# A change to a kernel

A Trainium2 kernel in raw Bass for eight cores. Each change is traced through the code before it is run; then its result is given, and at the end why.

## The inputs

The reference program's inputs, by name, type and shape, before any split over the cores:

~~~text
L0_attn_x: float32 [8, 1024, 256]
L0_attn_Wq_down: float32 [256, 1024]
L0_attn_Wk_down: float32 [256, 1024]
L0_attn_Wv_down: float32 [256, 1024]
L0_attn_Wq_up_c: float32 [64, 8]
L0_attn_Wq_up_e: float32 [64, 8]
L0_attn_Wk_up_c: float32 [64, 8]
L0_attn_Wk_up_e: float32 [64, 8]
L0_attn_Wv_up: float32 [64, 16]
L0_attn_Wc: float32 [256, 256]
L0_ffn_Win: float32 [256, 64]
L0_ffn_bin_: float32 [64]
L0_ffn_W1: float32 [64, 16]
L0_ffn_b1: float32 [64, 16]
L0_ffn_W2: float32 [64, 16]
L0_ffn_b2: float32 [64]
L0_ffn_Wout: float32 [64, 256]
L0_ffn_bout: float32 [256]
L0_c: float32 [8, 256]
L0_wmod: float32 [256, 1536]
L1_attn_W_in: float32 [1024, 256]
L1_attn_conv_w: float32 [512, 4]
L1_attn_conv_b: float32 [512]
L1_attn_A_log: float32 [16]
L1_attn_D: float32 [512]
L1_attn_W_x: float32 [96, 512]
L1_attn_W_dt: float32 [512, 64]
L1_attn_b_dt: float32 [512]
L1_attn_W_out: float32 [256, 512]
L1_ffn_W_exp: float32 [256, 1024]
L1_ffn_b_exp: float32 [1024]
L1_ffn_up_weights: float32 [10, 512, 2, 2]
L1_ffn_up_bias: float32 [1024]
L1_ffn_down_weights: float32 [10, 512, 2, 2]
L1_ffn_W_con: float32 [1024, 256]
L1_ffn_b_con: float32 [256]
L1_ffn_down_bias: float32 [256]
L1_c: float32 [8, 256]
L1_wmod: float32 [256, 1536]
~~~

## The kernel

This version passes the check below. Parts that the changes do not touch are left out, as marked.

~~~python
from contextlib import ExitStack
import concourse.bass as bass
from concourse import mybir
P = 128
ALU = mybir.AluOpType
ACT = mybir.ActivationFunctionType
F32 = mybir.dt.float32
BF16 = mybir.dt.bfloat16
I32 = mybir.dt.int32
AX_X = mybir.AxisListType.X
MASKED = -1e30
LN_EPS = 1e-5
HALF = 512
DONE = 10 ** 6
class Count:
    def __init__(self, sem, per, unit=1):
        self.sem, self.per, self.unit, self.made = sem, per, unit, 0
    def step(self, ins):
        self.made += 1
        ins.then_inc(self.sem, self.unit)
    def at(self, n):
        return n * self.unit
class After:
    def __init__(self, count, before):
        self.sem, self.step, self.count, self.before = count.sem, count.step, count, before
    def at(self, n):
        return self.count.at(self.before + n)
def adaln_kernel(nc, t):
    T, C = t["out"].shape
    H, L, DH, DE = 16, 64, 16, 8
    NT, CT, NH = T // P, C // P, T // HALF
    SCALE = float(DH) ** -0.5
    M, J = 64, 16
    DI, TAPS = t["L1_attn_conv_w"].shape
    R = t["L1_attn_W_dtT"].shape[0]
    S = t["L1_attn_A_log"].shape[0]
    DTL = DI // P
    F = t["L1_ffn_W_expT"].shape[0]
    FT = F // P
    LOW, HIGH = P.bit_length() - 1, FT.bit_length() - 1
    LOW_W = sum(FT * 2 ** (lv + 1) for lv in range(LOW))
    PIECES = 3
    PIECE_OF = ((0, 0, 0, 1, 1, 2), (0, 1, 2, 0, 1, 0))
    KROWS = len(PIECE_OF[0]) * DH
    NEAR = KROWS + PIECES
    HG = 4
    UNITS = [(g, half) for g in range(H // HG - 2) for half in range(NH)]
    UNITS += [(g, half) for half in range(NH) for g in range(H // HG - 2, H // HG)]
    BLOCKS = [(g * HG + h, q, k) for g, half in UNITS for q in range(half * NT // NH, (half + 1) * NT // NH)
              for k in range(q + 1) for h in range(HG)]
    PER_CHUNK = 8
    CHUNKS = len(BLOCKS) // PER_CHUNK
    SPARTS = [(h, q, a, min(a + HALF, (q + 1) * P)) for h in range(H) for q in range(NT)
# ... lines 54 to 56 left out
    MAXES, LAG = len(SPARTS) * HG // H, 2
    MAX_PER_STEP, LEAD = 4, 15
    MAX_STEPS = MAXES // MAX_PER_STEP
    STEPS = LEAD + CHUNKS + LAG + 1
    UP_TURNS = H // HG * (MAX_STEPS + 2)
    V_STEP, V_BANKS, UP_STEPS = 0, (4, 5), (10, 12, 14, 16)
    MADE, SSM_LOADS = 8, 9
    J_PE = J - 6
    HRING, URING, ABANKS, OUT_BANKS = 7, 4, (4, 6), (4, 5)
    SCALED, TURN_BANKS, SUM_BANKS = (4,), (0, 1, 2), (3,)
    Z_BANKS, Z_PLACE, Z_STEP = ((2, 3), (0, 1)), 90, 4
    XR = R + 2 * S
    TH, QU = NT // NH, HALF // 2
    FRONT, DBANKS, DOWN_BANKS = ((6, 7), (0, 1)), (4, 5), (2, 3)
    LN_BANKS = {1: FRONT, 2: FRONT, 3: ((0, 1), (6, 7))}
    X_BANK, XD_AT = 5, 58
    XR_BANKS = (FRONT[0], (1, 3))
    FRONT_STEP, RATE, LATE = LEAD + half_ends[-3] + LAG + 3, 2.20, 55
    GIVES_WAY = ((0, 0, 1), (51, 53, 2.0), (64, 86, 2.0), (70, 96, 1.5), (84, 117, 2.5))
    DOWN_PLACE = LATE + 1
    MAX_BANKS = (6, 7, 0, 1, 2, 3)
    def max_bank(n):
        return MAX_BANKS[n % len(MAX_BANKS)] if n < MAXES else MAX_BANKS[n % 2]
    with ExitStack() as ctx:
        def sb(name, shape, dt=F32):
            return ctx.enter_context(nc.sbuf_tensor(name, shape, dt))
        sems = {}
        def ev(name):
            if name not in sems:
                sems[name] = ctx.enter_context(nc.semaphore(name))
            return sems[name]
        counts = []
        def count(name, per, unit=1):
            counts.append((name, Count(ev(name), per, unit)))
            return counts[-1][1]
        PS = ctx.enter_context(nc.psum_tensor("PS", [P, 8, 512], F32))
# ... lines 93 to 128 left out
        X = sb("X", [P, NT, C])
# ... lines 130 to 136 left out
        n_rest = sb("n_rest", [HG * NT, P])
        n_pieces = sb("n_pieces", [HG * NT, PIECES, P], BF16)
        recip = sb("recip", [P, 2, NT])
        c_t = sb("c_t", [P, NT, S])
# ... lines 141 to 152 left out
        ARENA = 25856
        arena = sb("arena", [P, ARENA])
        def part(at, cols, dt=F32, rows=P):
            words = cols if dt == F32 else cols // 2
            assert at + words <= ARENA, (at, words)
            v = arena[0:rows, at:at + words]
            return v if dt == F32 else v.bitcast(dt)
        at = 0
# ... lines 161 to 165 left out
        def flat(tile):
            return tile[:, :, :].rearrange("p a n -> p (a n)")
# ... lines 168 to 170 left out
        MOD_ROWS = ((0, 3), (1, 0), (1, 3))
# ... lines 172 to 179 left out
        V_COLS = NT * H * (DH + 1)
        v_flat = part(16384, V_COLS + 16)
        v_aug = v_flat[:, 0:V_COLS].rearrange("p (i h d) -> p i h d", i=NT, h=H)
        P_AT, P_RING = 16384 + V_COLS + 16, 4
        rope_e, rope_r, qk_rest, pieces = [], [], [], []
        for at in (8192, P_AT):
            rope_e.append(part(at, T))
            rope_r.append(part(at + T, T))
            qk_rest.append(part(at + 2 * T, 2 * T).rearrange("p (e t) -> p e t", e=2))
            pieces.append(part(at + 4 * T, PIECES * 2 * T, BF16).rearrange("p (n e t) -> p n e t", n=PIECES, e=2))
        pT = [part(P_AT + i * PER_CHUNK * P, PER_CHUNK * P) for i in range(P_RING)]
        y_at = part(P_AT + P_RING * PER_CHUNK * P, NT * C).rearrange("p (i c) -> p i c", i=NT)
# ... lines 192 to 197 left out
        at = T * (HRING + 2)
# ... lines 199 to 214 left out
        def qk_psum_c(m):
            return PS[:, (0, 6)[m]:(0, 6)[m] + 2, :].rearrange("p a n -> p (a n)")
        def half_tiles(h):
            return slice(h * NT // NH, (h + 1) * NT // NH)
        def tokens(x, h):
            return x.rearrange("(i p) c -> p i c", p=P)[:, half_tiles(h), :]
        def dram(name, shape, dt=F32):
            return nc.dram_tensor(name, shape, dt, kind="Internal").ap()
        b_d = dram("b_d", (S, T))
        ones_d = dram("ones_d", (P, 384), BF16)
        x_loaded = [count(f"x_loaded_{h}", 1, 16) for h in range(NH)]
        x_stored = [count(f"x_stored_{n}", 1, 16) for n in range(NT // 2)]
        own = {"dve": count("dve_own", None), "pool": count("pool_own", None)}
        norm_ready = count("norm_ready", 1)
        xn_even = count("xn_even", NT // 2)
        xn_odd = count("xn_odd", NT // 2)
        hT_psum = count("hT_psum", NT)
        hT_ready = count("hT_ready", CT * NH)
        qk_psum = count("qk_psum", 6)
        qk_e_read = count("qk_e_read", 2)
        qk_r_read = count("qk_r_read", 2)
        v_psum = count("v_psum", NT)
        v_ready = count("v_ready", NT)
        roped = count("roped", 2)
        piece1 = count("piece1", 4)
        rest1 = count("rest1", 4)
        piece2 = count("piece2", 4)
        piece3 = count("piece3", 4)
        stacks_in = count("stacks_in", 4 * len(PIECE_OF[0]) + 1, 16)
        smax_psum = count("smax_psum", len(SPARTS))
        smax_read = count("smax_read", len(SPARTS))
        negm_ready = count("negm_ready", H // HG)
        negm_T = count("negm_T", H // HG)
        negm_split = count("negm_split", H // HG)
        negm_in = count("negm_in", PIECES * H // HG, 16)
        s_psum = count("s_psum", CHUNKS)
        p_ready = count("p_ready", CHUNKS)
        pv_done = count("pv_done", CHUNKS)
        oT_ready = count("oT_ready", NH * H // HG)
        o_psum = count("o_psum", NH * H // HG)
        o_read = count("o_read", NH * H // HG)
        gated = count("gated", 3)
        w_con_ready = count("w_con_ready", FT // 2)
        x_biased1 = count("x_biased1", NH)
        res_psum = count("res_psum", 2 * NT)
        x_added = count("x_added", 2 * NT)
        def halves(name, per):
            return [count(f"{name}_{h}", per) for h in range(NH)]
        def in_a_row(name, per):
            c = count(name, NH * per)
            return [After(c, h * per) for h in range(NH)]
        yT_psum, yT_ready = in_a_row("yT_psum", CT), in_a_row("yT_ready", CT)
        proj_psum, proj_added = in_a_row("proj_psum", 2), in_a_row("proj_added", 2)
        s0_psum, s0_ready = in_a_row("s0_psum", 1), in_a_row("s0_ready", 1)
# ... lines 269 to 278 left out
        NORMS = ((1, 0), (2, 0), (1, 1), (2, 1), (3, 0), (3, 1))
        def by_norm(name, per):
            c = count(name, len(NORMS) * per)
            return {n: [After(c, NORMS.index((n, h)) * per) for h in range(NH)] for n in (1, 2, 3)}
# ... lines 283 to 301 left out
        last_of = {
            "ln_a0": [(hT_ready, CT * NH)],
            "qkv": [(piece3, 4)],
            "attend": [],
        }
        def begins(eng, name):
            names = list(last_of)
            for c, n in last_of[names[names.index(name) - 1]]:
                eng.wait_ge(c.sem, c.at(n))
        def whole(bank):
            return PS[:, bank, :]
        def pair(bank):
            return PS[:, bank, :].rearrange("p (i c) -> p i c", i=2)
        def half_cols(h):
            return slice(h * HALF, (h + 1) * HALF)
        def due(parts):
            return [[next(steps), steps] for steps in parts]
        def advance(parts, until):
            while True:
                first = min(parts, key=lambda part: part[0])
                if first[0] > until:
                    return
                first[0] = next(first[1], DONE)
        def place(h, p):
            if h:
                return LATE + p
            first, at, rate = [way for way in GIVES_WAY if p >= way[0]][-1]
            return at + rate * (p - first)
        def at_step(st):
            return RATE * (st - FRONT_STEP)
        def own_step(engine, eng, ins):
            o = own[engine]
            o.step(ins)
            eng.wait_ge(o.sem, o.at(o.made))
        ROWS = len(PIECE_OF[0])
        def stack_piece(queue, m, n, e):
            stack = (q_st, k_st)[m]
            for i in range(ROWS):
                if PIECE_OF[m][i] == n:
                    rows = slice(ROWS * e + i, KROWS, 2 * ROWS)
                    stacks_in.step(queue.dma_start(stack[rows], pieces[m][:, n, e, :]))
        block = ctx.enter_context(nc.Block())
        @block.sync
        def _(sp):
            sp.dma_start(cT[:, :, :].rearrange("p l k -> p (l k)"), t["cT"]).then_inc(ev("c_loaded"), 16)
            for k in range(CT):
                sp.dma_start(wmod[0][k][:, 0:2 * C], t["L0_wmod"][k * P:(k + 1) * P, 0:2 * C]).then_inc(
                    ev("mod_a_loads"), 16)
            for h in range(NH):
                x_loaded[h].step(sp.dma_start(x_in[:, half_tiles(h), :], tokens(t["x"], h)))
            for m, n in enumerate("qkv"):
                sp.dma_start(wT[m], t[f"W{n}T"].rearrange("(k p) c -> p k c", p=P)).then_inc(
                    ev(f"{n}_loads"), 16)
            sp.dma_start(cos[:, :], t["cos"]).then_inc(ev("rope_loads"), 16)
            sp.dma_start(sin[:, :], t["sin"]).then_inc(ev("rope_loads"), 16)
            for k in range(CT):
                sp.dma_start(wmod[0][k][:, 2 * C:], t["L0_wmod"][k * P:(k + 1) * P, 2 * C:]).then_inc(ev("mod_loads"), 16)
                sp.dma_start(wmod[1][k], t["L1_wmod"][k * P:(k + 1) * P, :]).then_inc(ev("mod_loads"), 16)
            sp.wait_ge(ev("ones_row_set"), 1)
            sp.dma_start(ones_d, ones_row).then_inc(ev("ones_out"), 16)
            def load(name, dst, src):
                sp.dma_start(dst, src).then_inc(ev(name), 16)
            def by_rows(name):
                return t[name].rearrange("(k p) n -> p k n", p=P)
            load("attn_loads", w_c[:, :, :], by_rows("L0_attn_Wc"))
            load("ffn0_loads", w_in0[:, :, :], by_rows("L0_ffn_Win"))
            load("ffn0_loads", ffn0_rows[:, :], t["ffn0_rows"])
            load("ffn0_loads", bias_out0[:, :], t["L0_ffn_bout"].partition_broadcast(P))
            sp.wait_ge(ev("ones_out"), 16)
            def wait(c, n):
                sp.wait_ge(c.sem, c.at(n))
            wait(piece3, 1)
            for n in range(PIECES):
                stack_piece(sp, 0, n, 0)
            wait(stacks_in, 2 * ROWS)
            stacks_in.step(sp.dma_start(k_st[KROWS:NEAR].rearrange("n h t -> n (h t)"),
                                        ones_d.rearrange("a c -> (a c)").rearrange("(n x) -> n x", n=PIECES)))
            wait(piece3, 3)
            for n in range(PIECES):
                stack_piece(sp, 1, n, 0)
            sp.wait_ge(ev("mod_b_ready"), 2)
            sp.wait_ge(ev("mod_done"), 1)
            load("up_loads", X[:, :, :], by_rows("L1_ffn_W_expT"))
            load("up_loads", low_w[:, :], t["up_low"])
            load("high_loads", high_w[:, 0].rearrange("p l i j a -> p (l i j a)"), t["up_high"])
            load("high_loads", high_w[:, 1].rearrange("p l i j a -> p (l i j a)"), t["down_high"])
            load("high_loads", bexp[:, :], t["b_exp"])
            load("high_loads", up_bias[:, :], t["up_bias"])
            sp.wait_ge(ev("gates_ready"), 1)
            load("down_loads", w_con[:, :, :], by_rows("L1_ffn_W_con"))
            load("down_loads", bias_out1[:, :], t["L1_ffn_b_con"].partition_broadcast(P))
            load("down_loads", dn_bias, t["L1_ffn_down_bias"].partition_broadcast(P))
            load("ssm_loads", a_neg[:, :], t["L1_attn_A_log"].partition_broadcast(P))
            load("ssm_loads", w_in1[:, :, :], by_rows("L1_attn_W_inT"))
            load("ssm_loads", conv_w[:, :, :], by_rows("L1_attn_conv_w"))
            load("ssm_loads", conv_b[:, :], t["conv_b"])
            load("ssm_loads", b_dt[:, :], t["b_dt"])
            load("ssm_loads", d_all[:, :], t["L1_attn_D"].partition_broadcast(P))
            load("ssm_loads", w_x[:, :, 0:R + 2 * S], by_rows("L1_attn_W_xT"))
            load("ssm_loads", w_dt[:, :], t["L1_attn_W_dtT"])
            load("ssm_loads", w_out1[:, :, :], by_rows("L1_attn_W_outT"))
            sp.wait_ge(ev("up_paths"), 1)
            load("down_loads", low_w[:, :], t["down_low"])
            for hg in range(H // HG):
                wait(negm_split, hg + 1)
                for n in range(PIECES):
                    row = KROWS + n
                    negm_in.step(sp.dma_start(
                        q_st[row:row + 1, hg * HG:(hg + 1) * HG].rearrange("n h t -> n (h t)"),
                        n_pieces[:, n, :]))
            for h in range(NH):
                wait(x_rows_ready[h], 1)
                b_out[h].step(sp.dma_start(b_d[:, half_cols(h)], x_rows[R:R + S, half_cols(h)]))
            for h in range(NH):
                wait(b_out[h], 1)
            for s in range(S):
# ... lines 418 to 420 left out
                if s >= 2:
                    wait(u_ready, (s - 1) * DTL)
                bb_in[s % 2].step(sp.dma_start(bb[(s + 1) % 2], b_d[s].partition_broadcast(P)))
        @block.gpsimd
        def _(pool):
# ... lines 426 to 461 left out
            def high_level(x, side, m, scratch, done):
# ... lines 463 to 465 left out
                A, Bh = v[:, :, 0], v[:, :, 1]
                pieces = [(a, slice(a * step, (a + 1) * step)) for a in range(FT // 2 // step)]
                if step == 1:
                    pieces = [(None, slice(0, FT // 2))]
                def tile(half, a):
                    return half[:, :, 0] if a is None else half[:, a]
                def weight(i, j, pairs):
                    i, j = (j, i) if side else (i, j)
                    w = high_w[:, side, m, i, j, pairs]
                    return w.unsqueeze(2).broadcast_to([P, pairs.stop - pairs.start, n])
                t0, t1, t2 = (z[:, 0:FT // 2 * n].rearrange("p (a c) -> p a c", a=FT // 2) for z in scratch)
                def times(to, half, i, j):
                    for a, pairs in pieces:
                        ins = pool.tensor_tensor(to[:, pairs], tile(half, a), weight(i, j, pairs), ALU.mult)
                    return ins
                times(t0, A, 0, 0)
                times(t1, Bh, 0, 1)
                own_step("pool", pool, times(t2, A, 1, 0))
                for a, pairs in pieces:
                    ins = pool.tensor_tensor(tile(A, a), t0[:, pairs], t1[:, pairs], ALU.add)
                own_step("pool", pool, ins)
                own_step("pool", pool, times(t0, Bh, 1, 1))
                for a, pairs in pieces:
                    ins = pool.tensor_tensor(tile(Bh, a), t2[:, pairs], t0[:, pairs], ALU.add)
                ins.then_inc(ev(done), 1)
                steps_done[done] = steps_done.get(done, 0) + 1
                pool.wait_ge(ev(done), steps_done[done])
            steps_done = {}
            pool.wait_ge(ev("gates_ready"), 1)
            pool.wait_ge(ev("attn_loads"), 16)
            gated.step(pool.tensor_tensor(w_c[:, :, :], w_c[:, :, :],
                                          gates[:, 0:1, :].broadcast_to([P, CT, C]), ALU.mult))
            pool.wait_ge(ev("up_loads"), 32)
            paths("up_paths", True)
            pool.wait_ge(ev("ffn0_loads"), 16 * 3)
            own_step("pool", pool, pool.tensor_tensor(bias_out0[:, :], bias_out0[:, :], gates[:, 1, :], ALU.mult))
            gated.step(pool.tensor_tensor(w_out0[:, :], w_out0[:, :], gates[:, 1, :], ALU.mult))
            pool.wait_ge(ev("high_loads"), 64)
            pool.wait_ge(ev("down_loads"), 64)
            pool.wait_ge(ev("up_copied"), FT // 2 + 1)
            paths("down_paths", False)
            pool.wait_ge(ev("down_paths"), 1)
            for m in range(HIGH):
                high_level(X[:, :, :], 0, m, high_t, "up_levels")
            for m in range(HIGH):
                high_level(bexp[:, :].unsqueeze(2), 0, m, [bexp_t[:, i] for i in range(3)], "bias_levels")
            own_step("pool", pool, pool.tensor_tensor(gelu_b[:, :], bexp[:, :], up_bias[:, :], ALU.add))
            own_step("pool", pool, pool.tensor_tensor(bias_out1[:, :], bias_out1[:, :], dn_bias, ALU.add))
            own_step("pool", pool, pool.tensor_tensor(bias_out1[:, :], bias_out1[:, :], gates[:, 3, :], ALU.mult))
            pool.wait_ge(ev("ssm_loads"), 16 * SSM_LOADS)
            gated.step(pool.tensor_tensor(w_out1[:, :, :], w_out1[:, :, :],
                                          gates[:, 2:3, :].broadcast_to([P, DTL, C]), ALU.mult))
            for m in reversed(range(HIGH)):
                high_level(w_con[:, :, :], 1, m, high_t, "down_levels")
            def steps(h):
                yield place(h, 20)
                pool.wait_ge(ln_hT[1][h].sem, ln_hT[1][h].at(CT))
                rows = X[:, half_tiles(h), :]
                x_biased[h].step(pool.tensor_tensor(rows, rows, bias_out0[:, :].unsqueeze(1).broadcast_to([P, TH, C]),
                                                    ALU.add))
                for d in range(DTL):
                    yield place(h, 74 + 3 * d)
                    pool.wait_ge(dt_corr[h].sem, dt_corr[h].at(d + 1))
                    pool.wait_ge(dt_max[h].sem, dt_max[h].at(d + 1))
                    dt = dt_t[:, d, half_cols(h)]
                    dt_sum[h].step(pool.tensor_tensor(dt, dt, sp_c[h][d % 2], ALU.add))
# ... lines 532 to 545 left out
            for h in range(NH):
                pool.wait_ge(ln_hT[3][h].sem, ln_hT[3][h].at(CT))
                rows = X[:, half_tiles(h), :]
                x_biased1.step(pool.tensor_tensor(rows, rows, bias_out1[:, :].unsqueeze(1).broadcast_to([P, TH, C]),
                                                  ALU.add))
        @block.scalar
        def _(act):
            A = nc.scalar.activation
# ... lines 554 to 561 left out
                act.wait_ge(hT_psum.sem, hT_psum.at((g + 1) * NT // NH))
                for k in range(CT):
                    hT_ready.step(A(hT[:, k, g * HALF:(g + 1) * HALF], PS[:, 2 * k + g, :], ACT.Identity,
                                    bias=mod_b[:, 0, 1, k:k + 1], scale=mod_b[:, 0, 0, k:k + 1]))
            act.wait_ge(hT_ready.sem, hT_ready.at(CT * NH))
            begins(act, "qkv")
            def first_piece(u):
                m, e = divmod(u, 2)
                if e:
                    act.wait_ge(roped.sem, roped.at(m + 1))
                    src = rope_e[m]
                else:
                    act.wait_ge(qk_psum.sem, qk_psum.at(3 * m + 1))
                    src = qk_psum_c(m)
                piece1.step(A(pieces[m][:, 0, e], src, ACT.Copy))
            def second_piece(u):
                m, e = divmod(u, 2)
                act.wait_ge(rest1.sem, rest1.at(u + 1))
                piece2.step(A(pieces[m][:, 1, e], qk_rest[m][:, e], ACT.Copy))
            first_piece(0)
            second_piece(0)
            first_piece(1)
            first_piece(2)
            second_piece(1)
            second_piece(2)
            act.wait_ge(ev("ones_out"), 16)
            act.wait_ge(piece3.sem, piece3.at(2))
            for n in range(PIECES):
                stack_piece(act, 0, n, 1)
            first_piece(3)
            second_piece(3)
            act.wait_ge(stacks_in.sem, stacks_in.at(2 * ROWS))
            act.wait_ge(piece3.sem, piece3.at(4))
            for n in range(PIECES):
                stack_piece(act, 1, n, 1)
            act.wait_ge(ev("mod_done"), 1)
            A(gates[:, :, :].rearrange("p g c -> p (g c)"), PS[:, 0:2, :].rearrange("p a n -> p (a n)"),
              ACT.Copy).then_inc(ev("gates_copied"), 1)
            for i in range(NT):
                act.wait_ge(v_psum.sem, v_psum.at(i + 1))
                ins = A(v_aug[:, i, :, 0:DH], PS[:, V_BANKS[i % 2], 0:C].rearrange("p (h d) -> p h d", h=H), ACT.Copy)
                v_ready.step(ins)
            def up_product(r):
                act.wait_ge(ev("up_psum"), r + 1)
                A(X[:, 2 * r:2 * r + 2, :].rearrange("p f c -> p (f c)"), PS[:, 5, :], ACT.Copy).then_inc(
                    ev("up_copied"), 1)
                if r == FT // 2 - 1:
                    A(bexp[:, :], PS[:, 4, 0:FT], ACT.Copy).then_inc(ev("up_copied"), 1)
            def up_turned(r):
                act.wait_ge(ev("up_T"), r + 1)
                A(w_exp[:, r // 2, (r % 2) * HALF:(r % 2 + 1) * HALF], PS[:, 6 + r % 2, :], ACT.Copy).then_inc(
                    ev("w_exp_ready"), 1)
            def wait(c, n):
                act.wait_ge(c.sem, c.at(n))
            def norm_odd(n, h):
                act.wait_ge(ev("mod_b_ready"), 2)
                wait(ln_ready[n][h], 1)
                for i in range(h * TH + 1, (h + 1) * TH, 2):
                    ln_odd[n][h].step(A(normal[n][:, i], X[:, i], ACT.Identity, bias=norm[:, 5, i:i + 1],
                                        scale=norm[:, 4, i:i + 1]))
            def norm_turned(n, h):
                l, kind = n // 2, (n % 2) * 2
                wait(ln_xT[n][h], 1)
                for k in range(CT):
                    ln_hT[n][h].step(A(hT[:, k, half_cols(h)], whole(LN_BANKS[n][h][k]), ACT.Identity,
                                       bias=mod_b[:, l, kind + 1, k:k + 1], scale=mod_b[:, l, kind, k:k + 1]))
# ... lines 628 to 681 left out
            def keep_z(i):
                wait(z_psum, i + 1)
                z_kept.step(A(z_tiles[i], whole(Z_BANKS[i // TH][i % 2]), ACT.Copy))
            def gates_of_x():
                for i in range(TH):
                    yield Z_PLACE + Z_STEP * i + 2
                    keep_z(i)
# ... lines 689 to 701 left out
            def scale_states(s, i):
                n = s * len(SCALED) + SCALED.index(i)
                wait(h_T, s * NT + i + 1)
                if s:
                    wait(y_summed, n - len(SCALED) + 1)
                y_scaled.step(A(scaled_t[SCALED.index(i)], whole(TURN_BANKS[(s * NT + i) % len(TURN_BANKS)]), ACT.Copy,
                                scale=c_t[:, i, s:s + 1]))
# ... lines 709 to 758 left out
        def _(dve):
            V = nc.vector
            def own_(ins):
                own_step("dve", dve, ins)
            def rotated_columns():
                dve.wait_ge(ev("bd_loads"), 16)
                for m in range(2):
                    e = bd[:, m, 16:32].rearrange("p (n two) -> p n two", two=2)
                    r = bd[:, m, 32:48].rearrange("p (n two) -> p n two", two=2)
                    V.tensor_scalar(r[:, :, 0], e[:, :, 1], -1.0, None, ALU.mult).then_inc(ev("bd_ready"), 1)
                    V.tensor_copy(r[:, :, 1], e[:, :, 0]).then_inc(ev("bd_ready"), 1)
            def folded(m):
                dve.wait_ge(ev("fold_psum"), m + 1)
                for k in range(CT):
                    src = PS[:, 4 + 2 * m + k, 0:384].rearrange("p (a n j) -> p a n j", a=8, n=3)
                    for n in range(3):
                        dst = w_qk[:, k, m, n, :].rearrange("p (r a h) -> p h a r", a=8, h=2)
                        for h in range(2):
                            last = V.tensor_copy(dst[:, h], src[:, :, n, DE * h:DE * h + DE])
                last.then_inc(ev("folded"), 1)
            def folded_v():
                dve.wait_ge(ev("fold_psum"), 3)
                V.tensor_copy(w_v[:, :, :].rearrange("p k c -> p (k c)"), PS[:, 5, :]).then_inc(ev("folded"), 1)
            def modulation(first, scales, shifts):
                dst = mod_b[:, :, :, :].rearrange("p l n k -> p (l n) k")[:, first:first + 2 * scales.shape[1], :]
                V.tensor_scalar(dst[:, 0::2], scales, 1.0, None, ALU.add)
                V.tensor_copy(dst[:, 1::2], shifts).then_inc(ev("mod_b_ready"), 1)
            def later_modulations():
                dve.wait_ge(ev("made"), MADE)
                dve.wait_ge(ev("mod_psum"), 2)
                diagonal = ident[:, :].unsqueeze(1).broadcast_to([P, 2 * CT, P])
                for b in range(len(MOD_ROWS)):
                    last = V.tensor_tensor(mod_diag[:, b], mod_rows[:, b], diagonal, ALU.mult)
                own_(last)
                own_(V.tensor_reduce(mod_cols.rearrange("p b n k -> p (b n k)"), mod_diag, AX_X, ALU.add))
                modulation(2, mod_cols[:, :, 1], mod_cols[:, :, 0])
            def clamp_gates():
                dve.wait_ge(ev("gates_copied"), 1)
                own_(V.tensor_scalar(gate_sign, gates[:, :, :], 0.0, 2.0, ALU.is_ge, ALU.mult))
                own_(V.scalar_tensor_tensor(out=gates[:, :, :], in0=gates[:, :, :], scalar=-1.0, in1=gates[:, :, :],
                                            op0=ALU.mult, op1=ALU.max))
                own_(V.tensor_scalar(gates[:, :, :], gates[:, :, :], 0.25, None, ALU.max))
                V.scalar_tensor_tensor(out=gates[:, :, :], in0=gate_sign, scalar=1.0, in1=gates[:, :, :],
                                       op0=ALU.subtract, op1=ALU.mult).then_inc(ev("gates_ready"), 1)
            def inverse_root(ready, rows, chain):
                var, less_half, bits, y, r, less_mean = (norm[:, i, rows] for i in range(6))
                chain(V.tensor_scalar(var, mv[:, rows, 1], LN_EPS, None, ALU.add))
                V.tensor_scalar(less_half, var, -0.5, None, ALU.mult)
                chain(V.tensor_scalar(bits.bitcast(I32), var.bitcast(I32), 1, None, ALU.logical_shift_right))
                chain(V.tensor_scalar(r.bitcast(I32), bits.bitcast(I32), -1.0, float(0x5f3759df),
                                      ALU.mult, ALU.add))
                for _ in range(3):
                    chain(V.tensor_tensor(y, r, r, ALU.mult))
                    chain(V.tensor_tensor(y, y, less_half, ALU.mult))
                    chain(V.scalar_tensor_tensor(out=r, in0=y, scalar=1.5, in1=r, op0=ALU.add, op1=ALU.mult))
                ready.step(V.scalar_tensor_tensor(out=less_mean, in0=mv[:, rows, 0], scalar=-1.0, in1=r,
                                                  op0=ALU.mult, op1=ALU.mult))
            def normalize(x, chain):
                for i in range(NT):
                    last = V.bn_aggr(mv[:, i], bn[:, i])
                chain(last)
                inverse_root(norm_ready, slice(0, NT), chain)
                r = norm[:, 4]
                for i in range(0, NT, 2):
                    xn_even.step(V.tensor_scalar(xn[:, i], x[:, i], mv[:, i, 0:1], r[:, i:i + 1],
                                                 ALU.subtract, ALU.mult))
                dve.wait_ge(xn_even.sem, xn_even.at(NT // 2))
            def normalize_input(chain):
                for h in range(NH):
                    dve.wait_ge(x_loaded[h].sem, x_loaded[h].at(1))
                    for i in range(h * NT // NH, (h + 1) * NT // NH):
                        last = V.bn_stats(bn[:, i], x_in[:, i])
                chain(last)
                dve.wait_ge(ev("mod_psum"), 1)
                columns = PS[:, 3, 0:2 * CT].rearrange("p (n k) -> p n k", k=CT)
                modulation(0, columns[:, 0:1], columns[:, 1:2])
                normalize(x_in, chain)
# ... lines 836 to 843 left out
            def wait(c, n):
                dve.wait_ge(c.sem, c.at(n))
            def add_residuals(n, i, bank):
                wait(res_psum, n * NT + i + 1)
                x_added.step(V.tensor_tensor(X[:, i], X[:, i], PS[:, bank, 0:C], ALU.add))
                if n == 0 and i % TH:
                    wait(x_added, i)
                    V.bn_stats(bn[:, i - 1], X[:, i - 1])
                if n == 0 and i % TH == TH - 1:
                    wait(x_added, i + 1)
                    own_(V.bn_stats(bn[:, i], X[:, i]))
# ... lines 855 to 858 left out
            def times_cos(m):
                wait(qk_psum, 3 * m + 2)
                e = PS[:, (2, 0)[m]:(2, 0)[m] + 2, :].rearrange("p a n -> p (a n)")
                qk_e_read.step(V.tensor_tensor(rope_e[m], e, cos[:, :], ALU.mult))
            def turned(m):
                wait(qk_psum, 3 * m + 3)
                r = PS[:, (4, 2)[m]:(4, 2)[m] + 2, :].rearrange("p a n -> p (a n)")
                qk_r_read.step(V.tensor_tensor(rope_r[m], r, sin[:, :], ALU.mult))
                wait(qk_e_read, m + 1)
                wait(qk_r_read, m + 1)
                roped.step(V.tensor_tensor(rope_e[m], rope_e[m], rope_r[m], ALU.add))
            def rest(u):
                m, e = divmod(u, 2)
                if e:
                    wait(roped, m + 1)
                wait(piece1, u + 1)
                src = rope_e[m] if e else qk_psum_c(m)
                rest1.step(V.tensor_tensor(qk_rest[m][:, e], src, pieces[m][:, 0, e], ALU.subtract))
            def third_piece(u):
                m, e = divmod(u, 2)
                wait(piece2, u + 1)
                wait(rest1, u + 1)
                piece3.step(V.tensor_tensor(pieces[m][:, 2, e], qk_rest[m][:, e], pieces[m][:, 1, e],
                                            ALU.subtract))
            rest(0)
# ... lines 884 to 897 left out
            clamp_gates()
            wait(piece3, 4)
            def spread_w2():
                dve.wait_ge(ev("made"), MADE)
                dve.wait_ge(ev("ffn0_loads"), 16 * 3)
                for j in range(J_PE):
                    last = V.tensor_scalar(diag_w2[:, j], ident[:, :], w2[:, j:j + 1], None, ALU.mult)
                last.then_inc(ev("diag_ready"), 1)
            begins(dve, "attend")
            def row_maxima(n):
                h, q, a, z = SPARTS[n]
                wait(smax_psum, n + 1)
                smax_read.step(V.tensor_reduce(slots[:, h * NT + q, a // HALF:a // HALF + 1],
                                               PS[:, max_bank(n), 0:z - a], AX_X, ALU.max))
            def split_maxima(hg):
                wait(smax_read, (hg + 1) * MAXES)
                negm_ready.step(V.tensor_reduce(negm[:, :], slots[:, hg * HG * NT:(hg + 1) * HG * NT, :],
                                                AX_X, ALU.max, negate=True))
                wait(negm_T, hg + 1)
                if hg:
                    wait(negm_in, PIECES * hg)
                rows = PS[0:HG * NT, 6, 0:P]
                own_(V.tensor_copy(n_pieces[:, 0], rows))
                own_(V.tensor_tensor(n_rest[:, :], rows, n_pieces[:, 0], ALU.subtract))
                own_(V.tensor_copy(n_pieces[:, 1], n_rest[:, :]))
                negm_split.step(V.tensor_tensor(n_pieces[:, 2], n_rest[:, :], n_pieces[:, 1], ALU.subtract))
            def outputs_to_sbuf(n):
                wait(pv_done, half_ends[n] + 1)
                if n:
                    wait(o_psum, n)
                oT_ready.step(V.tensor_copy(oT[0], PS[:, 4, :]))
            def divide(n):
                hg, half = UNITS[n]
                wait(o_psum, n + 1)
                o = PS[:, 5, :].rearrange("p (i h d) -> p i h d", i=4, h=HG)
                own_(V.reciprocal(o_rec, o[:, :, :, DH]))
                for i in range(4):
                    ins = V.tensor_tensor(
                        y_at[:, 4 * half + i, hg * HG * DH:(hg + 1) * HG * DH].rearrange("p (h d) -> p h d", h=HG),
                        o[:, i, :, 0:DH], o_rec[:, i, :].unsqueeze(2).broadcast_to([P, HG, DH]), ALU.mult)
                o_read.step(ins)
            def residuals(h, psum, added, source):
                for p in range(2):
                    rows = slice(h * TH + 2 * p, h * TH + 2 * p + 2)
                    wait(psum, p + 1)
                    added.step(V.tensor_tensor(X[:, rows, :], source[:, rows, :], pair(FRONT[h][p]), ALU.add))
                wait(added, 2)
                for i in range(h * TH, (h + 1) * TH):
                    last = V.bn_stats(bn[:, i], X[:, i])
                own_(last)
            def norm_half(n, h):
                for i in range(h * TH, (h + 1) * TH):
                    last = V.bn_aggr(mv[:, i], bn[:, i])
                own_(last)
                inverse_root(ln_ready[n][h], half_tiles(h), own_)
                for i in range(h * TH, (h + 1) * TH, 2):
                    ln_even[n][h].step(V.tensor_scalar(normal[n][:, i], X[:, i], mv[:, i, 0:1], norm[:, 4, i:i + 1],
                                                       ALU.subtract, ALU.mult))
            def times_d(h, i):
                wait(d_psum[h], i + 1)
                d_read[h].step(V.tensor_tensor(y_s[:, h * TH + i], whole(DBANKS[i % 2]), d_all[:, :], ALU.mult))
# ... lines 959 to 1021 left out
            def down_weights():
                for r in range(FT // 2):
                    yield DOWN_PLACE + 5 * r + 2
                    dve.wait_ge(ev("down_psum"), r + 1)
                    w_con_ready.step(V.tensor_tensor(w_con[:, 2 * r:2 * r + 2, :], pair(DOWN_BANKS[r % 2]),
                                                     gates[:, 3:4, :].broadcast_to([P, 2, C]), ALU.mult))
# ... lines 1028 to 1044 left out
            ADDED = [i for i in range(NT) if i not in SCALED]
            def add_y(s, i):
                n = s * len(ADDED) + ADDED.index(i)
                wait(h_T, s * NT + i + 1)
                if s:
                    wait(y_added, n - len(ADDED) + 1)
                y_added.step(V.scalar_tensor_tensor(out=y_s[:, i], in0=whole(TURN_BANKS[(s * NT + i) % len(TURN_BANKS)]),
                                                    scalar=c_t[:, i, s:s + 1], in1=y_s[:, i],
                                                    op0=ALU.mult, op1=ALU.add))
# ... lines 1054 to 1066 left out
            AHEAD = len(ADDED) - 1
# ... lines 1068 to 1092 left out
        def _(pe):
            mm, tr = nc.tensor.matmul, nc.tensor.transpose
            def modulation(out, l, kind, k):
                for kk in range(CT):
                    c = kind * C + k * P
                    last = mm(out, wmod[l][kk][:, c:c + P], cT[:, l, kk:kk + 1], start=(kk == 0), stop=(kk == CT - 1))
                return last
            KINDS = (1, 0, 4, 3)
# ... lines 1101 to 1107 left out
            def fold(m, out):
                w = 32 if m == 2 else 48
                for k in range(CT):
                    for a in range(8):
                        last = mm(out(k)[:, a * w:(a + 1) * w], wT[m][:, a, k * P:(k + 1) * P], bd[:, m, 0:w],
                                  start=True, stop=True)
                return last
            def turn_xn(g):
                for i in range(g * NT // NH, (g + 1) * NT // NH):
                    c = (xn_even, xn_odd)[i % 2]
                    pe.wait_ge(c.sem, c.at(i // 2 + 1))
                    for k in range(CT):
                        last = tr(PS[:, 2 * k + g, (i % 4) * P:(i % 4 + 1) * P],
                                  xn[:, i, k * P:(k + 1) * P], ident[:, :])
                    hT_psum.step(last)
# ... lines 1123 to 1132 left out
            def wait(c, n):
                pe.wait_ge(c.sem, c.at(n))
# ... lines 1135 to 1166 left out
            def values(i):
                if i == 0:
                    pe.wait_ge(ev("folded"), 3)
                if i >= 2:
                    wait(v_ready, i - 1)
                for k in range(CT):
                    last = mm(PS[:, V_BANKS[i % 2], 0:C], hT[:, k, i * P:(i + 1) * P], w_v[:, k, :],
                              start=(k == 0), stop=(k == CT - 1))
                v_psum.step(last)
            def up_product(r):
                if r == 0:
                    wait(v_ready, NT)
                    pe.wait_ge(ev("up_paths"), 1)
                    pe.wait_ge(ev("gates_copied"), 1)
                    pe.wait_ge(ev("high_loads"), 64)
                else:
                    pe.wait_ge(ev("up_copied"), r)
                for f in (2 * r, 2 * r + 1):
                    mm(PS[:, 4, f:f + 1], path[:, f, :], bexp[:, f:f + 1], start=True, stop=True)
                    last = mm(PS[:, 5, (f % 2) * C:(f % 2 + 1) * C], path[:, f, :], X[:, f, :], start=True, stop=True)
                last.then_inc(ev("up_psum"), 1)
            def turn_up(r):
                if r == 0:
                    pe.wait_ge(ev("up_levels"), HIGH)
                    pe.wait_ge(ev("down_levels"), HIGH)
                    wait(negm_split, H // HG)
                if r >= 2:
                    pe.wait_ge(ev("w_exp_ready"), r - 1)
                k, f0 = r // 2, (r % 2) * 4
                for f in range(4):
                    last = tr(PS[:, 6 + r % 2, f * P:(f + 1) * P], X[:, f0 + f, k * P:(k + 1) * P], ident[:, :])
                last.then_inc(ev("up_T"), 1)
            def down_product(r):
                if r == 0:
                    pe.wait_ge(ev("down_paths"), 1)
                if r >= 2:
                    wait(w_con_ready, r - 1)
                for f in (2 * r, 2 * r + 1):
                    last = mm(PS[:, DOWN_BANKS[r % 2], (f % 2) * C:(f % 2 + 1) * C], path[:, f, :], w_con[:, f, :],
                              start=True, stop=True)
                last.then_inc(ev("down_psum"), 1)
            begins(pe, "attend")
            wait(rest1, 4)
            wait(stacks_in, 4 * len(PIECE_OF[0]) + 1)
            pe.wait_ge(ev("gates_copied"), 1)
            pe.wait_ge(ev("mod_b_ready"), 2)
            def scores_for_max(n):
                h, q, a, z = SPARTS[n]
                if n % MAXES == 0 and n:
                    wait(negm_split, n // MAXES)
                ring = len(MAX_BANKS) if n < MAXES else 2
                if n >= ring:
                    wait(smax_read, n - ring + 1)
                bank = max_bank(n)
                diag = z == (q + 1) * P
                last = mm(PS[:, bank, 0:z - a], q_st[0:KROWS, h, q * P:(q + 1) * P], k_st[0:KROWS, h, a:z],
                          start=True, stop=not diag)
                if diag:
                    last = mm(PS[:, bank, z - a - P:z - a], identb[:, :], mask_qk[:, :], start=False, stop=True)
                smax_psum.step(last)
            def scores(g, part_of):
                if g >= 2 and part_of == 0:
                    wait(p_ready, g - 1)
                for n in range(part_of * PER_CHUNK // 2, (part_of + 1) * PER_CHUNK // 2):
                    h, q, k = BLOCKS[PER_CHUNK * g + n]
                    o = PS[:, 2 * (g % 2) + n // 4, (n % 4) * P:(n % 4 + 1) * P]
                    last = mm(o, k_st[0:NEAR, h, k * P:(k + 1) * P], q_st[0:NEAR, h, q * P:(q + 1) * P],
                              start=True, stop=k < q)
                    if k == q:
                        last = mm(o, identb[:, :], mask_kq[:, :], start=False, stop=True)
                if part_of:
                    s_psum.step(last)
            def turn(n):
                wait(oT_ready, n + 1)
                if n:
                    wait(o_read, n)
                for i in range(4):
                    last = tr(PS[:, 5, i * P:(i + 1) * P], oT[0][:, i * P:(i + 1) * P], ident[:, :])
                o_psum.step(last)
# ... lines 1246 to 1262 left out
            def norm_half(n, h):
                for i in range(h * TH, (h + 1) * TH):
                    wait((ln_even, ln_odd)[i % 2][n][h], (i - h * TH) // 2 + 1)
                    for k in range(CT):
                        last = tr(PS[:, LN_BANKS[n][h][k], (i - h * TH) * P:(i - h * TH + 1) * P],
                                  normal[n][:, i, k * P:(k + 1) * P], ident[:, :])
                ln_xT[n][h].step(last)
            def turn_x(h, i):
                if i >= 2:
                    wait(d_read[h], i - 1)
                at = (h * TH + i) * P
                for d in range(DTL):
                    last = tr(PS[:, DBANKS[i % 2], d * P:(d + 1) * P], xs[:, d, at:at + P], ident[:, :])
                d_psum[h].step(last)
            def steps(h):
# ... lines 1278 to 1317 left out
                for i in range(TH):
                    rows = slice(M * (i // 2), M * (i // 2) + M)
                    last = mm(PS[:, FRONT[h][i // 2], (i % 2) * C:(i % 2 + 1) * C], g0[h][rows, (i % 2) * P:(i % 2 + 1) * P],
                              w_out0[rows, :], start=True, stop=True)
                    if i % 2:
                        ffn0_psum[h].step(last)
# ... lines 1324 to 1365 left out
            def gate_of_x(i):
                if i % TH >= 2:
                    wait(z_kept, i - 1)
                elif i < TH:
                    wait(w_con_ready, FT // 2)
                else:
                    wait(dt_max[1], DTL)
                for k in range(CT):
                    last = mm(whole(Z_BANKS[i // TH][i % 2]), hT[:, k, i * P:(i + 1) * P], w_in1[:, k, DI:2 * DI],
                              start=(k == 0), stop=(k == CT - 1))
                z_psum.step(last)
            def gates_of_x():
                for i in range(TH):
                    yield Z_PLACE + Z_STEP * i
                    gate_of_x(i)
            def down_weights():
                for r in range(FT // 2):
                    yield DOWN_PLACE + 5 * r
                    down_product(r)
            parts = due([steps(h) for h in range(NH)] + [down_weights(), gates_of_x()])
            for st in range(STEPS):
# ... lines 1387 to 1396 left out
                if g in unit_starts:
                    wait(negm_in, PIECES * (UNITS[unit_starts.index(g)][0] + 1))
                for part_of in range(2):
                    if 0 <= g < CHUNKS:
# ... lines 1401 to 1418 left out
            def sum_states(s, i):
                n, bank = s * len(SCALED) + SCALED.index(i), SUM_BANKS[SCALED.index(i)]
                if s == 0:
                    mm(whole(bank), ident[:, :], y_s[:, i], start=True, stop=False)
                wait(y_scaled, n + 1)
                y_summed.step(mm(whole(bank), ident[:, :], scaled_t[SCALED.index(i)], start=False, stop=(s == S - 1)))
            def turned_used(n):
                s, i = divmod(n, NT)
                before = len([x for x in SCALED if x < i])
                if i in SCALED:
                    wait(y_scaled, s * len(SCALED) + before + 1)
                else:
                    wait(y_added, s * (NT - len(SCALED)) + i - before + 1)
# ... lines 1432 to 1493 left out
CORES = 8
_TRANSPOSED = {
# ... lines 1496 to 1499 left out
_COLUMNS = {"conv_b": "L1_attn_conv_b", "b_dt": "L1_attn_b_dt", "up_bias": "L1_ffn_up_bias", "b_exp": "L1_ffn_b_exp"}
_AS_THEY_COME = [
# ... lines 1502 to 1505 left out
def low_levels(weights, low, down):
# ... lines 1507 to 1511 left out
    for lv in (reversed(range(low)) if down else range(low)):
        s = 2 ** lv
        bit = (p >> lv) & 1
        if down:
            a = np.arange(size // (2 * s))[None, None, :]
            pair = (f * (size // (2 * s)) + a) * s + p % s
            both = [weights[lv][pair, bit, h] for h in range(2)]
            levels.append(np.stack(both, axis=3).reshape(size, -1))
        else:
            r = np.arange(s)[None, None, :]
            pair = ((f * size + p) >> (lv + 1)) * s + r
            both = [weights[lv][pair, h, bit] for h in range(2)]
            levels.append(np.stack(both, axis=2).reshape(size, -1))
    return np.concatenate(levels, axis=1)
def high_levels(weights, low):
    size = 2 ** low
    w = weights[low:].reshape(weights.shape[0] - low, -1, size, 2, 2)
    return w.transpose(2, 0, 3, 4, 1).reshape(size, -1)
def kernel(**inputs):
# ... lines 1531 to 1536 left out
    def give(name, a):
        a = np.ascontiguousarray(a)
        arrays[f"in_{name}"] = a
        t[name] = nc.dram_tensor(f"in_{name}", a.shape, _mybir.dt.from_np(a.dtype), kind="ExternalInput").ap()
# ... lines 1541 to 1543 left out
    for core in range(CORES):
# ... lines 1545 to 1554 left out
    for name, source in _COLUMNS.items():
        give(name, np.asarray(inputs[source]).reshape(-1, P).T)
    rows = [np.asarray(inputs[f"L0_ffn_{n}"]) for n in ("bin_", "b2", "W1", "b1", "W2", "Wout")]
    rows = np.concatenate([r.reshape(r.shape[0], -1) for r in rows], axis=1)
    give("ffn0_rows", np.concatenate([rows, rows], axis=0))
    up = [[np.asarray(inputs[f"L0_attn_{n}"]) for n in names] for names in
          (("Wq_up_c", "Wq_up_e"), ("Wk_up_c", "Wk_up_e"), ("Wv_up",))]
    L, DE = up[0][0].shape
# ... lines 1563 to 1574 left out
    T, DE = x.shape[1], 8
    inv = (1.0 / np.float32(10000.0) ** (np.arange(0, DE, 2, dtype=np.float32) / np.float32(DE))).astype(np.float32)
    angle = (np.arange(T, dtype=np.float32)[:, None] * inv[None, :]).astype(np.float32)
    rows = np.repeat(np.concatenate([angle, angle], axis=1).T, 16, axis=0)
    give("cos", np.cos(rows).astype(np.float32))
    give("sin", np.sin(rows).astype(np.float32))
    t["out"] = nc.dram_tensor("out_0", x.shape[1:], _mybir.dt.float32, kind="ExternalOutput").ap()
    adaln_kernel(nc, t)
    r = _run(nc, [{**arrays, **o} for o in own], core_ids=list(range(CORES)))
    return np.stack([r.results[core]["out_0"] for core in range(CORES)])
~~~

## The check

Each version is built for the chip and then run in the instruction-level simulator with its race detector on. The run must end, and the outputs must be finite and agree with the reference within bounds. A version can fail by a data race, a semaphore race, a deadlock, NaN or inf, wrong values, a read of memory that it has not written, or a refusal by the build. The simulator fills memory that was never written with NaN and refuses most reads of bytes that still belong to an earlier tile.

## Change 1, to the kernel above

~~~diff
--- before.py
+++ after.py
@@ -240,7 +240,8 @@
         rest1 = count("rest1", 4)
         piece2 = count("piece2", 4)
         piece3 = count("piece3", 4)
-        stacks_in = count("stacks_in", 4 * len(PIECE_OF[0]) + 1, 16)
+        stacks_in = count("stacks_in", 2 * len(PIECE_OF[0]) + 1, 16)
+        stacks_in_pool = count("stacks_in_pool", 2 * len(PIECE_OF[0]), 16)
         smax_psum = count("smax_psum", len(SPARTS))
         smax_read = count("smax_read", len(SPARTS))
         negm_ready = count("negm_ready", H // HG)
@@ -334,12 +335,12 @@
             o.step(ins)
             eng.wait_ge(o.sem, o.at(o.made))
         ROWS = len(PIECE_OF[0])
-        def stack_piece(queue, m, n, e):
+        def stack_piece(queue, landed, m, n, e):
             stack = (q_st, k_st)[m]
             for i in range(ROWS):
                 if PIECE_OF[m][i] == n:
                     rows = slice(ROWS * e + i, KROWS, 2 * ROWS)
-                    stacks_in.step(queue.dma_start(stack[rows], pieces[m][:, n, e, :]))
+                    landed.step(queue.dma_start(stack[rows], pieces[m][:, n, e, :]))
         block = ctx.enter_context(nc.Block())
         @block.sync
         def _(sp):
@@ -372,13 +373,14 @@
                 sp.wait_ge(c.sem, c.at(n))
             wait(piece3, 1)
             for n in range(PIECES):
-                stack_piece(sp, 0, n, 0)
-            wait(stacks_in, 2 * ROWS)
+                stack_piece(sp, stacks_in, 0, n, 0)
+            wait(stacks_in, ROWS)
+            wait(stacks_in_pool, ROWS)
             stacks_in.step(sp.dma_start(k_st[KROWS:NEAR].rearrange("n h t -> n (h t)"),
                                         ones_d.rearrange("a c -> (a c)").rearrange("(n x) -> n x", n=PIECES)))
             wait(piece3, 3)
             for n in range(PIECES):
-                stack_piece(sp, 1, n, 0)
+                stack_piece(sp, stacks_in, 1, n, 0)
             sp.wait_ge(ev("mod_b_ready"), 2)
             sp.wait_ge(ev("mod_done"), 1)
             load("up_loads", X[:, :, :], by_rows("L1_ffn_W_expT"))
@@ -491,6 +493,15 @@
                 steps_done[done] = steps_done.get(done, 0) + 1
                 pool.wait_ge(ev(done), steps_done[done])
             steps_done = {}
+            pool.wait_ge(ev("ones_out"), 16)
+            pool.wait_ge(piece3.sem, piece3.at(2))
+            for n in range(PIECES):
+                stack_piece(pool, stacks_in_pool, 0, n, 1)
+            pool.wait_ge(stacks_in.sem, stacks_in.at(ROWS))
+            pool.wait_ge(stacks_in_pool.sem, stacks_in_pool.at(ROWS))
+            pool.wait_ge(piece3.sem, piece3.at(4))
+            for n in range(PIECES):
+                stack_piece(pool, stacks_in_pool, 1, n, 1)
             pool.wait_ge(ev("gates_ready"), 1)
             pool.wait_ge(ev("attn_loads"), 16)
             gated.step(pool.tensor_tensor(w_c[:, :, :], w_c[:, :, :],
@@ -584,16 +595,8 @@
             first_piece(2)
             second_piece(1)
             second_piece(2)
-            act.wait_ge(ev("ones_out"), 16)
-            act.wait_ge(piece3.sem, piece3.at(2))
-            for n in range(PIECES):
-                stack_piece(act, 0, n, 1)
             first_piece(3)
             second_piece(3)
-            act.wait_ge(stacks_in.sem, stacks_in.at(2 * ROWS))
-            act.wait_ge(piece3.sem, piece3.at(4))
-            for n in range(PIECES):
-                stack_piece(act, 1, n, 1)
             act.wait_ge(ev("mod_done"), 1)
             A(gates[:, :, :].rearrange("p g c -> p (g c)"), PS[:, 0:2, :].rearrange("p a n -> p (a n)"),
               ACT.Copy).then_inc(ev("gates_copied"), 1)
@@ -1207,7 +1210,8 @@
                 last.then_inc(ev("down_psum"), 1)
             begins(pe, "attend")
             wait(rest1, 4)
-            wait(stacks_in, 4 * len(PIECE_OF[0]) + 1)
+            wait(stacks_in, 2 * len(PIECE_OF[0]) + 1)
+            wait(stacks_in_pool, 2 * len(PIECE_OF[0]))
             pe.wait_ge(ev("gates_copied"), 1)
             pe.wait_ge(ev("mod_b_ready"), 2)
             def scores_for_max(n):
~~~

### Trace

1. The hunks in order.
   - Counts: `stacks_in` drops from `4 * 6 + 1 = 25` to 13 steps of 16. A new `stacks_in_pool` has 12 steps of 16.
   - `stack_piece` takes the count as `landed`.
   - SP: the q and k stacks for e=0 step `stacks_in`. The wait of 12 becomes 6 on each count.
   - Pool: two groups of DMAs for e=1 with their waits, placed before `gates_ready`.
   - ACT: the same DMAs and their waits are removed.
   - PE: the wait of 25 becomes 13 and 12.
   - Buffers: `q_st`, `k_st`, `pieces[0]`, `pieces[1]`. No bank or shape changes.

2. Counts. `PIECE_OF[0]` is (0,0,0,1,1,2) and `PIECE_OF[1]` is (0,1,2,0,1,0), so the n loop over 0, 1, 2 issues 3+2+1 = 6 DMAs for either m. SP makes 6 (q), 1 (ones) and 6 (k), which is 13 steps and 208. Pool makes 6 and 6, which is 12 steps and 192. Both equal the declared `per`, and PE waits for 208 and 192, the full totals.

3. Can a wait be met by the wrong increments? SP waits for `stacks_in` at 96. Only its own six q DMAs have been issued by then, and a DMA completion is not ordered with its neighbours, so 96 needs all six in full. SP then waits for `stacks_in_pool` at 96. Could Pool's k DMAs supply part of that? Pool issues them only after its own `pool.wait_ge(stacks_in_pool.sem, ...at(ROWS))`, so 96 was reached by the six q DMAs alone. In the other direction, Pool waits for `stacks_in` at 96, and SP's seventh increment is issued only after SP saw 96. The value may exceed 96 when Pool looks, but the first 96 are still the q ones. The Trainium skill's page "DMA: Bandwidth & Descriptors" warns that two DMAs in flight on one semaphore can fill an intermediate count. Every increment beyond a waited 96 is issued only after its own engine has seen that 96, and PE waits for the full totals, so that warning does not bite.

4. Is there a cycle? SP's q group needs `piece3` at 1. Pool's q group needs `ones_out` (SP, issued and waited for earlier) and `piece3` at 2. DVE's third pieces need `piece2` from ACT: u=0 is `second_piece(0)`, u=1 is `second_piece(1)`, and both come before the removed block. Pool's later group needs `piece3` at 4, from `second_piece(3)`. That now follows `first_piece(3)` directly, and its inputs are `roped` at 2 and `rest1` at 4 from DVE. Does DVE wait for Pool in there? The printed `clamp_gates` needs `gates_copied`, from ACT after `mod_done`, and comes after the third pieces. `spread_w2` and `later_modulations` wait for `made` at 8. The printed Pool code after the insertion does not increment `made`, so `made` comes before the insertion or from elsewhere. Pool next waits for `gates_ready`, which follows from DVE and ACT alone. No edge returns to Pool's new waits.

5. Data read by Pool's DMAs. `pieces[0][:, n, 1]` for n = 0, 1, 2 is written under `piece1`, `piece2` and `piece3`. `third_piece(1)` waits for `piece2` at 2 and `rest1` at 2, and `rest(1)` waits for `piece1` at 2, so `piece3` at 2 covers all three. For m=1, e=1 the unit is u=3, covered by `piece3` at 4 in the same way. ACT's program order had hidden nothing here: the cross-engine chain carries both ACT writes.

6. Data written. Rows are `slice(6 + i, 96, 12)`, so i=0 gives 6, 18, ..., 90 and i=5 gives 11, ..., 95: eight partitions each. SP's e=0 rows are residues 0 to 5 mod 12, and the ones rows are 96 to 98. All are disjoint. Each destination of 8 x 16 x 1024 elements matches a source of 128 x 1024.

7. Is the DMA legal from Pool? It is bf16 to bf16, a plain copy, SBUF to SBUF, with the partition step in dim 0 of the destination. "DMA: Bandwidth & Descriptors" lists transpose as the kind tied to SP and ACT; a plain copy on GpSimd is software-generated and allowed. With 2 KiB rows there are about 128 runs per DMA, no flood of descriptors. Separate counts also keep the software and hardware queues off one semaphore.

8. The waits that left ACT. ACT's next writes are `gates`, then `v_aug` at words 16384 to 18560 (V_COLS = 8 x 16 x 17 = 2176). `pieces[0]` is at 12288 to 15360, the second rope set starts at P_AT = 18576, and `pieces[1]` is at 22672 to 25744. `v_aug` touches none of them. The gates copy reads banks 0 and 1 after `mod_done`; the stack DMAs never protected PSUM.

9. Later reuse of `pieces[1]` and the rope set. `pT` covers 18576 to 22672 and `y_at` 22672 to 24720. Can ACT write `pT`, or DVE `y_at`, while Pool's k DMAs read `pieces[1]`? The scores and maxima on PE come after its waits for 208 and 192 and `begins(pe, "attend")` at `piece3` 4. `divide` waits for `o_psum`, downstream of PE. The exponentials' own lines are left out, but their input is the scores from PE, so the chain closes there.

10. Who relied on `gates_copied` implying that q had landed? ACT used to wait for 12 completions before that copy. Pool now waits for 6 + 6 itself before `gates_ready`, and so does SP before its loads. DVE's `clamp_gates` writes `gate_sign`, whose place is not printed; if it lay inside `pieces[0]`, the old wait would have ordered it and the new code would not. Similarly, `mod_diag` has no printed address, and ACT's early `v_aug` writes lost the `piece3` at 4 wait. Both are left-out lines and give no finding.

11. ACT neighbours. `second_piece(3)` is followed by `mod_done` and the gates copy, which read nothing that `second_piece(3)` writes. Pool neighbours: the DMAs precede `gated` on `w_c`, which is no operand of theirs.

12. Weighing. No printed line yields a race, a cycle or a wrong count. The riskiest new access is Pool's k group reading `pieces[1]`, which `y_at` and the attention phase later reuse. It is closed by `wait(stacks_in_pool, 2 * len(PIECE_OF[0]))` on PE. What remains is the unprinted placement of `gate_sign` and `mod_diag`, where a fault would be a data race. The forecast is that the version passes.

Verdict before the run: it passes the check (chance of passing: 75 in 100).

### Result

The version passed the check. It also gave the right result on a Trainium2 chip.

## Why change 1 passed

A near version failed with a data race:

~~~text
RaceCondition: Single-core race (core 0)
WRITE(arena) without proper synchronization with prior op READ(arena) that updates ones_out to 16, but this WRITE only waited on ones_out >= 0. Both are SDMA packets (numbered per (queue, engine) ring, over the whole run, in the order their producers registered them): prior is packets on HWDGE queue of SP (qSPDynamicHW) engines 0,1,2,3,4,5,6,7,8,9,10,11,12,13,14,15 (#14 on engine 0); current is packets on SWDGE queue 0 (qPoolDynamic) engines 0,1,2,3,4,5,6,7 (#0 on engine 0): different DMA queues, and nothing but a waited semaphore orders packets across queues. Remedy: wait the earlier DMA's se [cut]
[cut]
~~~

From that version to this one (the hunks that bear on the fault; 4 others are left out):

~~~diff
--- before.py
+++ after.py
@@ -492,11 +494,13 @@
                 pool.wait_ge(ev(done), steps_done[done])
             steps_done = {}
+            pool.wait_ge(ev("ones_out"), 16)
             pool.wait_ge(piece3.sem, piece3.at(2))
             for n in range(PIECES):
-                stack_piece(pool, 0, n, 1)
-            pool.wait_ge(stacks_in.sem, stacks_in.at(2 * ROWS))
+                stack_piece(pool, stacks_in_pool, 0, n, 1)
+            pool.wait_ge(stacks_in.sem, stacks_in.at(ROWS))
+            pool.wait_ge(stacks_in_pool.sem, stacks_in_pool.at(ROWS))
             pool.wait_ge(piece3.sem, piece3.at(4))
             for n in range(PIECES):
-                stack_piece(pool, 1, n, 1)
+                stack_piece(pool, stacks_in_pool, 1, n, 1)
             pool.wait_ge(ev("gates_ready"), 1)
             pool.wait_ge(ev("attn_loads"), 16)
~~~

The place most likely to break is Pool's first stack DMA. It writes rows of `q_st` while SP's `sp.dma_start(ones_d, ones_row)` may still be reading arena bytes. `pool.wait_ge(ev("ones_out"), 16)` keeps this right. ACT's wait on `ones_out` protected the e=1 stack in the passing kernel and was removed with the block.

The near version lacked that Pool line. Its message names a WRITE(arena) by the first Pool packets (`#0`), which "only waited on ones_out >= 0", against SP's READ that updates `ones_out` to 16. The eight engines fit eight destination partitions. That `ones_row` and `q_st` overlap follows from the message; their placement is not printed.

`piece3` at 2 does not stand in, since no printed DVE or ACT line before it waits for that read. The deciding rule is the message's and the skill's DMA page's: across queues, only a waited completion semaphore orders DMAs.

The same diff also splits the count. Each intermediate wait, 96 on `stacks_in` and 96 on `stacks_in_pool`, covers its queue's six q DMAs, since the next increment of that count is issued only after its engine has seen that 96. The cut message shows no fault from the former shared count; that part is not run alone.

The trace in hindsight. The forecast was right, but the deciding wait was met only in step 4, as a cycle edge ("needs `ones_out`"), never as the guard of bytes SP reads. Step 6 checked the stack rows against each other and not against `ones_row`.

Step 4 is false in "now follows `first_piece(3)` directly": those two calls were already adjacent. The first removed block stood between `second_piece(2)` and `first_piece(3)`. Step 4 also says too much with "follows from DVE and ACT alone": ACT's gates copy waits for `mod_done`, which no printed DVE or ACT line increments, so that edge was not traced. The run ended, so it closes no cycle.

Step 12 called the k group riskiest; the near version broke at the q group. The other totals (208, 192, 18576, 22672, 25744) recount correctly. Steps 9 and 10 rested on left-out lines; the pass shows no checker fault from `gate_sign` or `mod_diag`.

To carry over. When DMAs move to another engine's queue, carry over each wait that stood before them and name the earlier read or write it protects, including a DMA still reading the bytes about to be overwritten.
